# Last tile's feed-forward tail: chunk-by-chunk down projection over four PSUM banks, residual adds, and per-block output stores

A Trainium2 kernel in raw Bass, reviewed for correctness before it was run.

## The reference

~~~python
import numpy as np
import jax
import jax.numpy as jnp
def _softmax(x, axis=-1):
    return jax.nn.softmax(x, axis=axis)
def _gelu(x):
    return jax.nn.gelu(x, approximate=True)
def _silu(x):
    return jax.nn.silu(x)
def _sigmoid(x):
    return jax.nn.sigmoid(x)
def _layernorm(x, axis=-1, eps=1e-05):
    m = jnp.mean(x, axis=axis, keepdims=True)
    v = jnp.var(x, axis=axis, keepdims=True)
    return (x - m) / jnp.sqrt(v + eps)
def _scatter_add(tgt, idx, src, axis=0):
    return tgt.at[idx].add(src)
def _segment_sum(src, seg, n):
    return jax.ops.segment_sum(src, seg, n)
kernel_name = 'mk_xattn_seq_d1_seqx_r8_0bb894'
def setup_inputs(seed: int=0):
    np.random.seed(seed)
    _w = jnp.asarray
    def _rec_inputs():
        import jax
        import jax.numpy as jnp
        _rk = jax.random.key(seed)
        x = -0.0002928 + 1 * jax.random.normal(jax.random.fold_in(_rk, 1), (128, 64, 128), jnp.float32)
        _lenS = 64 - jax.random.randint(jax.random.fold_in(_rk, 7), (128,), 0, max(1, 64 // 4) + 1, jnp.int32)
        _lenS2 = 64 - jax.random.randint(jax.random.fold_in(_rk, 8), (128,), 0, max(1, 64 // 4) + 1, jnp.int32)
        _ctx_768P = jax.random.normal(jax.random.fold_in(_rk, 11), (128, 16, 96), jnp.float32)
        _ctx_768c = jax.random.dirichlet(jax.random.fold_in(_rk, 511), 0.3 * jnp.ones((16,), jnp.float32), (128, 64))
        _ctx_768t = jnp.einsum('bsk,bkd->bsd', _ctx_768c, _ctx_768P)
        _ctx_768t = _ctx_768t * jax.lax.rsqrt(jnp.mean(jnp.square(_ctx_768t)) + 1e-12) * 0.953939
        ctx_768 = -0.00423632 + 0.9977 * (_ctx_768t + 0.3 * jax.random.normal(jax.random.fold_in(_rk, 611), (128, 64, 96), jnp.float32))
        return (x, ctx_768)
    x, ctx_768 = _rec_inputs()
    def _L0_xattn_setup():
        import jax, jax.numpy as jnp
        import numpy as np
        DIM, HEADS, DHEAD, CTX_DIM = (128, 16, 64, 96)
        INNER = HEADS * DHEAD
        FF_HID = 4 * DIM
        EPS = 1e-05
        def _ln(x, g, b):
            mu = jnp.mean(x, axis=-1, keepdims=True)
            var = jnp.mean(jnp.square(x - mu), axis=-1, keepdims=True)
            return (x - mu) * jax.lax.rsqrt(var + EPS) * g + b
        def _attn(x, ctx, Wq, Wk, Wv, Wo, bo):
            b, n, _ = x.shape
            m = ctx.shape[1]
            q = (x @ Wq).reshape(b, n, HEADS, DHEAD)
            k = (ctx @ Wk).reshape(b, m, HEADS, DHEAD)
            v = (ctx @ Wv).reshape(b, m, HEADS, DHEAD)
            scale = DHEAD ** (-0.5)
            sim = jnp.einsum('bihd,bjhd->bhij', q, k) * scale
            attn = jax.nn.softmax(sim, axis=-1)
            out = jnp.einsum('bhij,bjhd->bihd', attn, v).reshape(b, n, INNER)
            return out @ Wo + bo
        key = jax.random.key(seed)
        ks = jax.random.split(key, 24)
        def w(k, shape, fan_in):
            return jax.random.normal(k, shape, jnp.float32) * fan_in ** (-0.5)
        inp = {'x': jax.random.normal(ks[0], (2, 256, DIM), jnp.float32), 'context': jax.random.normal(ks[1], (2, 77, CTX_DIM), jnp.float32), 'Wq1': w(ks[2], (DIM, INNER), DIM), 'Wk1': w(ks[3], (DIM, INNER), DIM), 'Wv1': w(ks[4], (DIM, INNER), DIM), 'Wo1': w(ks[5], (INNER, DIM), INNER), 'bo1': jnp.zeros((DIM,), jnp.float32), 'Wq2': w(ks[6], (DIM, INNER), DIM), 'Wk2': w(ks[7], (CTX_DIM, INNER), CTX_DIM), 'Wv2': w(ks[8], (CTX_DIM, INNER), CTX_DIM), 'Wo2': w(ks[9], (INNER, DIM), INNER), 'bo2': jnp.zeros((DIM,), jnp.float32), 'Wp': w(ks[10], (DIM, 2 * FF_HID), DIM), 'bp': jnp.zeros((2 * FF_HID,), jnp.float32), 'W2': w(ks[11], (FF_HID, DIM), FF_HID), 'b2': jnp.zeros((DIM,), jnp.float32), 'g1': jnp.ones((DIM,), jnp.float32), 'be1': jnp.zeros((DIM,), jnp.float32), 'g2': jnp.ones((DIM,), jnp.float32), 'be2': jnp.zeros((DIM,), jnp.float32), 'g3': jnp.ones((DIM,), jnp.float32), 'be3': jnp.zeros((DIM,), jnp.float32)}
        return inp
    _L0_xattn_all = _L0_xattn_setup()
    _L0_xattn_in = {k: v for k, v in _L0_xattn_all.items() if k in ('Wq1', 'Wk1', 'Wv1', 'Wo1', 'bo1', 'Wq2', 'Wk2', 'Wv2', 'Wo2', 'bo2', 'Wp', 'bp', 'W2', 'b2', 'g1', 'be1', 'g2', 'be2', 'g3', 'be3')}
    del _L0_xattn_all
    return {'x': x, 'ctx_768': ctx_768, 'L0_xattn_Wq1': _L0_xattn_in['Wq1'], 'L0_xattn_Wk1': _L0_xattn_in['Wk1'], 'L0_xattn_Wv1': _L0_xattn_in['Wv1'], 'L0_xattn_Wo1': _L0_xattn_in['Wo1'], 'L0_xattn_bo1': _L0_xattn_in['bo1'], 'L0_xattn_Wq2': _L0_xattn_in['Wq2'], 'L0_xattn_Wk2': _L0_xattn_in['Wk2'], 'L0_xattn_Wv2': _L0_xattn_in['Wv2'], 'L0_xattn_Wo2': _L0_xattn_in['Wo2'], 'L0_xattn_bo2': _L0_xattn_in['bo2'], 'L0_xattn_Wp': _L0_xattn_in['Wp'], 'L0_xattn_bp': _L0_xattn_in['bp'], 'L0_xattn_W2': _L0_xattn_in['W2'], 'L0_xattn_b2': _L0_xattn_in['b2'], 'L0_xattn_g1': _L0_xattn_in['g1'], 'L0_xattn_be1': _L0_xattn_in['be1'], 'L0_xattn_g2': _L0_xattn_in['g2'], 'L0_xattn_be2': _L0_xattn_in['be2'], 'L0_xattn_g3': _L0_xattn_in['g3'], 'L0_xattn_be3': _L0_xattn_in['be3']}
def reference(x, ctx_768, L0_xattn_Wq1, L0_xattn_Wk1, L0_xattn_Wv1, L0_xattn_Wo1, L0_xattn_bo1, L0_xattn_Wq2, L0_xattn_Wk2, L0_xattn_Wv2, L0_xattn_Wo2, L0_xattn_bo2, L0_xattn_Wp, L0_xattn_bp, L0_xattn_W2, L0_xattn_b2, L0_xattn_g1, L0_xattn_be1, L0_xattn_g2, L0_xattn_be2, L0_xattn_g3, L0_xattn_be3):
    import jax
    import jax.numpy as jnp
    def _L0_xattn_ref(x, context, Wq1, Wk1, Wv1, Wo1, bo1, Wq2, Wk2, Wv2, Wo2, bo2, Wp, bp, W2, b2, g1, be1, g2, be2, g3, be3):
        import jax, jax.numpy as jnp
        import numpy as np
        DIM, HEADS, DHEAD, CTX_DIM = (128, 16, 64, 96)
        INNER = HEADS * DHEAD
        FF_HID = 4 * DIM
        EPS = 1e-05
        def _ln(x, g, b):
            mu = jnp.mean(x, axis=-1, keepdims=True)
            var = jnp.mean(jnp.square(x - mu), axis=-1, keepdims=True)
            return (x - mu) * jax.lax.rsqrt(var + EPS) * g + b
        def _attn(x, ctx, Wq, Wk, Wv, Wo, bo):
            b, n, _ = x.shape
            m = ctx.shape[1]
            q = (x @ Wq).reshape(b, n, HEADS, DHEAD)
            k = (ctx @ Wk).reshape(b, m, HEADS, DHEAD)
            v = (ctx @ Wv).reshape(b, m, HEADS, DHEAD)
            scale = DHEAD ** (-0.5)
            sim = jnp.einsum('bihd,bjhd->bhij', q, k) * scale
            attn = jax.nn.softmax(sim, axis=-1)
            out = jnp.einsum('bhij,bjhd->bihd', attn, v).reshape(b, n, INNER)
            return out @ Wo + bo
        h = _ln(x, g1, be1)
        x = _attn(h, h, Wq1, Wk1, Wv1, Wo1, bo1) + x
        h = _ln(x, g2, be2)
        x = _attn(h, context, Wq2, Wk2, Wv2, Wo2, bo2) + x
        h = _ln(x, g3, be3)
        y = h @ Wp + bp
        a, gate = (y[..., :FF_HID], y[..., FF_HID:])
        x = a * jax.nn.gelu(gate, approximate=False) @ W2 + b2 + x
        return x
    x = _L0_xattn_ref(x, ctx_768, L0_xattn_Wq1, L0_xattn_Wk1, L0_xattn_Wv1, L0_xattn_Wo1, L0_xattn_bo1, L0_xattn_Wq2, L0_xattn_Wk2, L0_xattn_Wv2, L0_xattn_Wo2, L0_xattn_bo2, L0_xattn_Wp, L0_xattn_bp, L0_xattn_W2, L0_xattn_b2, L0_xattn_g1, L0_xattn_be1, L0_xattn_g2, L0_xattn_be2, L0_xattn_g3, L0_xattn_be3)
    return x
_drawn_inputs = setup_inputs
def setup_inputs(seed=0):
    import zlib
    import numpy as np
    out = dict(_drawn_inputs(seed))
    spreads = {'L0_xattn_bo1': (0.0, 0.1),
     'L0_xattn_bo2': (0.0, 0.1),
     'L0_xattn_bp': (0.0, 0.1),
     'L0_xattn_b2': (0.0, 0.1),
     'L0_xattn_g1': (1.0, 0.2),
     'L0_xattn_be1': (0.0, 0.1),
     'L0_xattn_g2': (1.0, 0.2),
     'L0_xattn_be2': (0.0, 0.325),
     'L0_xattn_g3': (1.0, 0.2),
     'L0_xattn_be3': (0.0, 0.1)}
    factors = {}
    for name, (base, spread) in spreads.items():
        noise = np.random.default_rng([zlib.crc32(name.encode()), seed]).standard_normal(out[name].shape)
        drawn = base * np.exp(spread * noise) if base else spread * noise
        out[name] = jnp.asarray(drawn.astype(out[name].dtype))
    for name, factor in factors.items():
        out[name] = (out[name] * factor).astype(out[name].dtype)
    return out
~~~

## The kernel before

This version passed the check below.

~~~python
from contextlib import ExitStack
import concourse.bass as bass
from concourse import mybir
ALU = mybir.AluOpType
ACT = mybir.ActivationFunctionType
F32 = mybir.dt.float32
F32R = mybir.dt.float32r
AX_X = mybir.AxisListType.X
P = 128
SEQ = 64
DH = 64
HEADS = 16
CTX = 96
FF = 512
EPS = 1e-5
SCALE = DH ** -0.5
TOK = 512
PAIRS = TOK // P
HALF = HEADS // 2
HP = HALF // 2
STEPS = 2 * 2 * PAIRS
BLOCKS = STEPS // PAIRS
FFC = FF // P
LN1_AT, LN2_AT, LN3_AT = PAIRS, 2 * PAIRS, 0
FF_AT = PAIRS
GELU_AT = FF_AT + FFC
TURN_BY_DVE = GELU_AT + 1
DOWN_AT = 11
def wait(eng, sem, value):
    if not (isinstance(value, int) and value <= 0):
        eng.wait_ge(sem, value)
def f32(ap):
    return ap.bitcast(F32)
def block_kernel(nc, x, ctxT, wqT, wkT, wv, wo, bo, wp, bp, w2, b2, ln_g, ln_b, out):
    n_tiles = x.shape[0] // TOK
    assert ctxT.shape == (n_tiles, CTX, TOK) and n_tiles >= 4
    with ExitStack() as stack:
        def sb(name, shape, dt=F32):
            return stack.enter_context(nc.sbuf_tensor(name, shape, dt))
        def pb(name, shape):
            return stack.enter_context(nc.psum_tensor(name, shape, F32))
        def sem(name):
            return stack.enter_context(nc.semaphore(name))
        m_hi = [sb(f"m{a}_hi", [P, HEADS, P], F32R) for a in (1, 2)]
        m_lo = [sb(f"m{a}_lo", [P, HEADS, P], F32R) for a in (1, 2)]
        wv_hi = [sb(f"wv{a}_hi", [P, HEADS * DH], F32R) for a in (1, 2)]
        wv_lo = [sb(f"wv{a}_lo", [P, HEADS * DH], F32R) for a in (1, 2)]
        wo_sb = [sb(f"wo{a}_sb", [P, HEADS // 2, P]) for a in (1, 2)]
        wp_hi = sb("wp_hi", [P, 2 * FF], F32R)
        wp_lo = sb("wp_lo", [P, 2 * FF], F32R)
        w2_sb = sb("w2_sb", [P, FFC, P])
        bo_sb = [sb(f"bo{a}_sb", [P, P]) for a in (1, 2)]
        b2_sb = sb("b2_sb", [P, P])
        bp_sb = sb("bp_sb", [P, 2 * FFC])
        g_sb = sb("g_sb", [P, 3])
        be_sb = sb("be_sb", [P, 3])
        ident = sb("ident", [P, P])
        minus_half = sb("minus_half", [P, 1])
        eps_sb = sb("eps_sb", [P, 1])
        x_in = sb("x_in", [P, PAIRS, P])
        x_bo1 = sb("x_bo1", [P, PAIRS, P])
        x1 = sb("x1", [P, PAIRS, P])
        x1_bo2 = sb("x1_bo2", [P, PAIRS, P])
        x2 = sb("x2", [P, PAIRS, P])
        x2_b2 = sb("x2_b2", [P, PAIRS, P])
        y_out = sb("y_out", [P, PAIRS, P])
        z = sb("z", [P, 2, P])
        stats = sb("stats", [P, 6])
        mean_var = [sb(f"mean_var{k}", [P, 2, 2]) for k in (1, 2, 3)]
        var_eps = [sb(f"var_eps{k}", [P, 2]) for k in (1, 2, 3)]
        rstd = [sb(f"rstd{k}", [P, 2]) for k in (1, 2, 3)]
        h1, h2, h3 = (sb(f"h{k}", [P, TOK]) for k in (1, 2, 3))
        h1_hi, h1_lo = sb("h1_hi", [P, TOK], F32R), sb("h1_lo", [P, TOK], F32R)
        h3_hi, h3_lo = sb("h3_hi", [P, TOK], F32R), sb("h3_lo", [P, TOK], F32R)
        c_in = sb("c_in", [P, TOK])
        c_hi, c_lo = sb("c_hi", [P, TOK], F32R), sb("c_lo", [P, TOK], F32R)
        gate = sb("gate", [P, FFC, TOK])
        up = sb("up", [P, FFC, TOK])
        keys = sb("keys", [P, 2, HALF, TOK])
        values = sb("values", [P, 2, PAIRS, HALF * DH])
        probs = sb("probs", [P, 4, HP, P])
        probsT = sb("probsT", [P, 2, HP, P])
        attnT = sb("attnT", [P, 2, HP, 2, SEQ])
        row_max = sb("row_max", [P, 2, 2 * HP])
        row_sum = sb("row_sum", [P, 2, 2 * HP])
        row_inv = sb("row_inv", [P, 2, 2 * HP])
        scores_ps = pb("scores_ps", [P, 512])
        turn_ps = pb("turn_ps", [P, HP, P])
        attn_ps = pb("attn_ps", [P, 2, 512])
        key_ps = [pb(f"key_ps{i}", [P, 512]) for i in range(2)]
        value_ps = pb("value_ps", [P, 512])
        ln_ps = pb("ln_ps", [P, 512])
        proj_ps = attn_ps[:, 0, 256:384]
        down_ps = ln_ps[:, 256:384]
        W = HEADS * DH
        raw = [keys[:, a, :, :].rearrange("p h t -> p (h t)") for a in (0, 1)]
        wqT_raw = [r[:, 0:W].rearrange("p (c n) -> p c n", n=P) for r in raw]
        cdim = [P, CTX]
        wkT_raw = [r[:, W:W + HEADS // 2 * n].rearrange("p (c n) -> p c n", n=n) for r, n in zip(raw, cdim)]
        wv_raw = [raw[0][:, 2 * W:3 * W], gate[:, :, :].rearrange("p c t -> p (c t)")[:, 0:W]]
        wp_raw = up[:, :, :].rearrange("p c t -> p (c t)")[:, 0:2 * FF]
        banks = [scores_ps[:, :], turn_ps[:, :, :].rearrange("p a b -> p (a b)"), attn_ps[:, 0, :],
                 attn_ps[:, 1, :]]
        qk_loaded = [sem(f"qk_loaded{a}") for a in (1, 2)]
        v_loaded = [sem(f"v_loaded{a}") for a in (1, 2)]
        p_loaded = sem("p_loaded")
        ln_loaded = sem("ln_loaded")
        bo1_loaded = sem("bo1_loaded")
        small_loaded = sem("small_loaded")
        out_w_loaded = sem("out_w_loaded")
        const_made = sem("const_made")
        m_full = sem("m_full")
        w_hi_done = sem("w_hi_done")
        w_lo_done = sem("w_lo_done")
        x_loaded = sem("x_loaded")
        ctx_loaded = sem("ctx_loaded")
        stored = sem("stored")
        stat_done = [sem(f"stat_done{k}") for k in (1, 2, 3)]
        raw_stat = sem("raw_stat")
        eps_added = sem("eps_added")
        rstd_done = [sem(f"rstd_done{k}") for k in (1, 2, 3)]
        z_done = [sem(f"z_done{k}") for k in (1, 2, 3)]
        turned = [sem(f"ln_turned{k}") for k in (1, 2, 3)]
        h_done = [sem(f"h_done{k}") for k in (1, 2, 3)]
        hi_done = [sem(f"hi_done{k}") for k in (1, 2, 3)]
        lo_done = [sem(f"lo_done{k}") for k in (1, 2, 3)]
        c_hi_done = sem("c_hi_done")
        c_lo_done = sem("c_lo_done")
        key_full = sem("key_full")
        key_done = sem("key_done")
        value_full = sem("value_full")
        value_done = sem("value_done")
        scores_full = sem("scores_full")
        max_done = sem("max_done")
        sub_done = sem("sub_done")
        exp_done = sem("exp_done")
        sum_done = sem("sum_done")
        inv_done = sem("inv_done")
        probs_done = sem("probs_done")
        turn_full = sem("turn_full")
        probsT_done = sem("probsT_done")
        attn_full = sem("attn_full")
        attnT_done = sem("attnT_done")
        proj_full = sem("proj_full")
        res_done = sem("res_done")
        x_bo1_done = sem("x_bo1_done")
        x1_bo2_done = sem("x1_bo2_done")
        x2_b2_done = sem("x2_b2_done")
        gate_full = sem("gate_full")
        gate_done = sem("gate_done")
        up_full = sem("up_full")
        up_done = sem("up_done")
        gelu_done = sem("gelu_done")
        gated = sem("gated")
        down_full = sem("down_full")
        out_done = sem("out_done")
        LN, SMALL, OUT_W = 16 * 2, 16 * 3, 16 * 3
        M_BANKS = 4
        WV_PART, WP_PART = [M_BANKS + 1, 2 * M_BANKS + 2], 2 * M_BANKS + 3
        def windows_from_1(eng, window):
            window(1, True, True, True)
            with eng.Fori(2, n_tiles - 1) as T:
                window(T, True, True, True)
            window(n_tiles - 1, True, True, False)
            window(n_tiles, True, False, False)
        FIRST_LN, FIRST_PROJ = range(LN1_AT - 1, LN1_AT + PAIRS + 1), range(STEPS - PAIRS, STEPS)
        FIRST_TURN, FIRST_SPLIT = LN1_AT, LN1_AT + 1
        WV2_AFTER, WP_AFTER = PAIRS - 2, 2 * PAIRS
        def ln_item(s, prev, cur, nxt):
            for k, at, off, on in ((1, LN1_AT, 1, nxt), (2, LN2_AT, 0, cur), (3, LN3_AT, -1, prev)):
                if on and at <= s < at + PAIRS:
                    return k, s - at, off
            return None
        def ln_item_next(s, prev, cur, nxt):
            if s == STEPS - 1:
                return (3, 0, 0) if cur else None
            return ln_item(s + 1, prev, cur, nxt)
        def eps_count(T, s, prev, cur, nxt):
            in_window = sum(ln_item_next(q, prev, cur, nxt) is not None for q in range(s + 1))
            if isinstance(T, int):
                before = {-1: 0, 0: PAIRS}.get(T, PAIRS + (2 * PAIRS + 1) + 3 * PAIRS * (T - 1))
                if T == n_tiles:
                    before -= PAIRS
            else:
                before = PAIRS + (2 * PAIRS + 1) - 3 * PAIRS + 3 * PAIRS * T
            return before + in_window
        block = stack.enter_context(nc.Block())
        @block.sync
        def _(sp):
            def load_x(t):
                wait(sp, z_done[0], PAIRS * t)
                wait(sp, x_bo1_done, PAIRS * t)
                sp.dma_start(x_in[:, :, :], x[bass.ts(t, TOK), :].rearrange("(c p) d -> p c d", p=P))\
                    .then_inc(x_loaded, 16)
            def load_ctx(t):
                wait(sp, c_lo_done, t)
                sp.dma_start(c_in[0:CTX, :], ctxT[bass.ts(t, 1), :, :].rearrange("a c t -> c (a t)"))\
                    .then_inc(ctx_loaded, 16)
            def store(t):
                sp.wait_ge(out_done, PAIRS * t + PAIRS)
                sp.dma_start(out[bass.ts(t, TOK), :].rearrange("(c p) d -> p c d", p=P), y_out[:, :, :])\
                    .then_inc(stored, 16)
            load_x(0)
            for a in range(2):
                sp.dma_start(wqT_raw[a], wqT[a].rearrange("(c p) n -> p c n", p=P)).then_inc(qk_loaded[a], 16)
                sp.dma_start(wkT_raw[a], wkT[a].rearrange("(c p) n -> p c n", p=P)).then_inc(qk_loaded[a], 16)
                sp.dma_start(wv_raw[a][0:cdim[a], :], wv[a]).then_inc(v_loaded[a], 16)
            sp.dma_start(wp_raw, wp).then_inc(p_loaded, 16)
            load_ctx(0)
            load_x(1)
            load_ctx(1)
            with sp.Fori(2, n_tiles) as t:
                load_x(t)
                load_ctx(t)
                store(t - 2)
            for t in (n_tiles - 2, n_tiles - 1):
                store(t)
            sp.wait_ge(stored, 16 * n_tiles)
        @block.gpsimd
        def _(pool):
            pool.memset(minus_half[:, :], -0.5).then_inc(const_made, 1)
            pool.memset(ident[:, :], 0.0).then_inc(const_made, 1)
            pool.memset(eps_sb[:, :], EPS).then_inc(const_made, 1)
            pool.wait_ge(const_made, 3)
            pool.affine_select(out=ident[:, :], in_=ident[:, :], compare_op=ALU.not_equal, fill=1.0, base=0,
                               pattern=[[-1, P]], channel_multiplier=1).then_inc(const_made, 1)
            pool.wait_ge(const_made, 4)
            def window(T, prev, cur, nxt, steps=range(STEPS)):
                for s in steps:
                    G = STEPS * T + s
                    if item := ln_item_next(s, prev, cur, nxt):
                        k, i, off = item
                        n = PAIRS * (T + off) + i
                        wait(pool, stat_done[k - 1], n + 1)
                        slot = i % 2
                        pool.tensor_tensor(var_eps[k - 1][:, slot:slot + 1], mean_var[k - 1][:, slot, 1:2],
                                           eps_sb[:, :], ALU.add).then_inc(eps_added, 1)
                        wait(pool, eps_added, eps_count(T, s, prev, cur, nxt))
                        pool.tensor_tensor(rstd[k - 1][:, slot:slot + 1], var_eps[k - 1][:, slot:slot + 1],
                                           minus_half[:, :], ALU.pow).then_inc(rstd_done[k - 1], 1)
                    if prev and s < PAIRS:
                        n = PAIRS * (T - 1) + s
                        cols = slice(s * P, (s + 1) * P)
                        wait(pool, hi_done[2], n + 1)
                        pool.tensor_tensor(h3_lo[:, cols], h3[:, cols], f32(h3_hi[:, cols]), ALU.subtract)\
                            .then_inc(lo_done[2], 1)
                        wait(pool, res_done, STEPS * (T - 1) + 3 * PAIRS + s + 1)
                        pool.tensor_tensor(x2_b2[:, s, :], x2[:, s, :], b2_sb[:, :], ALU.add)\
                            .then_inc(x2_b2_done, 1)
                    if nxt and LN1_AT <= s < LN1_AT + PAIRS:
                        i = s - LN1_AT
                        wait(pool, x_loaded, 16 * (T + 2))
                        wait(pool, res_done, STEPS * T + i + 1)
                        pool.tensor_tensor(x_bo1[:, i, :], x_in[:, i, :], bo_sb[0][:, :], ALU.add)\
                            .then_inc(x_bo1_done, 1)
                    if nxt and LN1_AT < s <= LN1_AT + PAIRS:
                        i = s - LN1_AT - 1
                        cols = slice(i * P, (i + 1) * P)
                        wait(pool, hi_done[0], PAIRS * (T + 1) + i + 1)
                        pool.tensor_tensor(h1_lo[:, cols], h1[:, cols], f32(h1_hi[:, cols]), ALU.subtract)\
                            .then_inc(lo_done[0], 1)
                    if cur and s == 2:
                        wait(pool, c_hi_done, T + 1)
                        pool.tensor_tensor(c_lo[0:CTX, :], c_in[0:CTX, :], f32(c_hi[0:CTX, :]), ALU.subtract)\
                            .then_inc(c_lo_done, 1)
                    if cur and LN2_AT <= s < LN2_AT + PAIRS:
                        i = s - LN2_AT
                        wait(pool, res_done, STEPS * T + PAIRS + i + 1)
                        pool.tensor_tensor(x1_bo2[:, i, :], x1[:, i, :], bo_sb[1][:, :], ALU.add)\
                            .then_inc(x1_bo2_done, 1)
                    if prev and cur and GELU_AT < s <= GELU_AT + 2:
                        wait(pool, gelu_done, T)
                        wait(pool, up_done, FFC * T)
                        for j in range(2 * (s - GELU_AT - 1), 2 * (s - GELU_AT)):
                            pool.tensor_tensor(up[:, j, :], up[:, j, :], gate[:, j, :], ALU.mult)\
                                .then_inc(gated, 1)
            window(-1, False, False, True, range(FIRST_LN.start, FIRST_TURN))
            pool.wait_ge(bo1_loaded, 16)
            window(-1, False, False, True, range(FIRST_TURN, FIRST_LN.stop))
            pool.wait_ge(small_loaded, SMALL)
            window(0, False, True, True)
            windows_from_1(pool, window)
        @block.scalar
        def _(act):
            act.dma_start(g_sb[:, :], ln_g).then_inc(ln_loaded, 16)
            act.dma_start(be_sb[:, :], ln_b).then_inc(ln_loaded, 16)
            act.dma_start(bo_sb[0][:, :], bo[0].partition_broadcast(P)).then_inc(bo1_loaded, 16)
            act.dma_start(bp_sb[:, :], bp).then_inc(small_loaded, 16)
            for dst, src in ((bo_sb[1], bo[1]), (b2_sb, b2)):
                act.dma_start(dst[:, :], src.partition_broadcast(P)).then_inc(small_loaded, 16)
            for a in range(2):
                act.dma_start(wo_sb[a][:, :, :], wo[a].rearrange("(c p) n -> p c n", p=P))\
                    .then_inc(out_w_loaded, 16)
            act.dma_start(w2_sb[:, :, :], w2.rearrange("(c p) n -> p c n", p=P)).then_inc(out_w_loaded, 16)
            def m_high_part(a, n):
                heads = m_hi[a][0:cdim[a], :, :].rearrange("p (c q) n -> p c q n", q=2)
                par, c = n // 2, n % 2
                act.wait_ge(m_full, M_BANKS * a + n + 1)
                act.activation(heads[:, 4 * c:4 * c + 4, par, :],
                               banks[n][0:cdim[a], :].rearrange("p (c n) -> p c n", n=P),
                               ACT.Copy, scale=SCALE).then_inc(w_hi_done, 1)
            def wv_high_part(a):
                act.wait_ge(v_loaded[a], 16)
                act.activation(wv_hi[a][0:cdim[a], :], wv_raw[a][0:cdim[a], :], ACT.Copy).then_inc(w_hi_done, 1)
            def window(T, prev, cur, nxt, steps=range(STEPS)):
                for s in steps:
                    G = STEPS * T + s
                    lagged = cur if s >= 2 else prev
                    if lagged and s != TURN_BY_DVE:
                        wait(act, turn_full, G - 1)
                        wait(act, attn_full, G - 3)
                        act.activation(probsT[:, s % 2, :, :], turn_ps[:, :, :], ACT.Copy)\
                            .then_inc(probsT_done, 1)
                    j = G + PAIRS
                    projecting = cur if s < STEPS - PAIRS else nxt
                    buf = (s // PAIRS + 1) % 2
                    def key_copy(u):
                        wait(act, key_full, 2 * j + u + 1)
                        act.activation(keys[:, buf, 2 * (s % PAIRS) + u, :], key_ps[u][:, :], ACT.Copy)\
                            .then_inc(key_done, 1)
                    if projecting:
                        if s % PAIRS == 0:
                            wait(act, scores_full, j - PAIRS)
                        key_copy(0)
                    if prev and s < PAIRS:
                        cols = slice(s * P, (s + 1) * P)
                        wait(act, h_done[2], PAIRS * (T - 1) + s + 1)
                        act.activation(h3_hi[:, cols], h3[:, cols], ACT.Copy).then_inc(hi_done[2], 1)
                    if nxt and LN1_AT < s <= LN1_AT + PAIRS:
                        i = s - LN1_AT - 1
                        cols = slice(i * P, (i + 1) * P)
                        wait(act, h_done[0], PAIRS * (T + 1) + i + 1)
                        act.activation(h1_hi[:, cols], h1[:, cols], ACT.Copy).then_inc(hi_done[0], 1)
                    if lagged:
                        wait(act, attn_full, G - 1)
                        wait(act, proj_full, G - 3)
                        act.activation(attnT[:, s % 2, :, :, :].rearrange("p h b q -> p b h q"),
                                       attn_ps[:, :, 0:HP * SEQ].rearrange("p b (h q) -> p b h q", q=SEQ),
                                       ACT.Copy).then_inc(attnT_done, 1)
                    if projecting:
                        key_copy(1)
                        wait(act, value_full, j + 1)
                        wait(act, attn_full, j - 2 * PAIRS + 1)
                        act.activation(values[:, buf, s % PAIRS, :], value_ps[:, :], ACT.Copy)\
                            .then_inc(value_done, 1)
                    if cur:
                        wait(act, sub_done, G + 1)
                        e = probs[:, s % 4, :, :]
                        act.activation(e, e, ACT.Exp).then_inc(exp_done, 1)
                    if cur and s == 1:
                        wait(act, ctx_loaded, 16 * (T + 1))
                        act.activation(c_hi[0:CTX, :], c_in[0:CTX, :], ACT.Copy).then_inc(c_hi_done, 1)
                    if prev and FF_AT <= s < FF_AT + FFC:
                        i = s - FF_AT
                        wait(act, gate_full, FFC * (T - 1) + i + 1)
                        wait(act, gated, FFC * (T - 1))
                        act.activation(gate[:, i, :], key_ps[0][:, :], ACT.Identity if cur else ACT.Gelu,
                                       bias=bp_sb[:, FFC + i:FFC + i + 1]).then_inc(gate_done, 1)
                    if prev and cur and s == GELU_AT:
                        wait(act, gate_done, FFC * T)
                        act.activation(gate[:, :, :], gate[:, :, :], ACT.Gelu).then_inc(gelu_done, 1)
            for s in FIRST_LN:
                window(-1, False, False, True, (s,))
                if s >= FIRST_SPLIT:
                    m_high_part(0, s - FIRST_SPLIT)
            wv_high_part(0)
            for n, s in enumerate(FIRST_PROJ):
                window(-1, False, False, True, (s,))
                m_high_part(1, n)
            for s in range(STEPS):
                window(0, False, True, True, (s,))
                if s == WV2_AFTER:
                    wv_high_part(1)
                if s == WP_AFTER:
                    act.wait_ge(p_loaded, 16)
                    act.activation(wp_hi[:, :], wp_raw, ACT.Copy).then_inc(w_hi_done, 1)
            act.wait_ge(small_loaded, SMALL)
            windows_from_1(act, window)
        @block.vector
        def _(dve):
            def low_part(n, dst, src, hi, rows):
                dve.wait_ge(w_hi_done, n)
                dve.tensor_tensor(dst[0:rows, :], src[0:rows, :], f32(hi[0:rows, :]), ALU.subtract)\
                    .then_inc(w_lo_done, 1)
            def m_low_part(a, n):
                hi = f32(m_hi[a][0:cdim[a], :, :]).rearrange("p (c q) n -> p c q n", q=2)
                lo = m_lo[a][0:cdim[a], :, :].rearrange("p (c q) n -> p c q n", q=2)
                par, c = n // 2, n % 2
                dve.wait_ge(w_hi_done, (M_BANKS + 1) * a + n + 1)
                dve.scalar_tensor_tensor(out=lo[:, 4 * c:4 * c + 4, par, :],
                                         in0=banks[n][0:cdim[a], :].rearrange("p (c n) -> p c n", n=P),
                                         scalar=SCALE, in1=hi[:, 4 * c:4 * c + 4, par, :],
                                         op0=ALU.mult, op1=ALU.subtract).then_inc(w_lo_done, 1)
            def wv_low_part(a):
                low_part(WV_PART[a], wv_lo[a], wv_raw[a], wv_hi[a], cdim[a])
            def ln_out(k, i, off, T, h):
                wait(dve, turned[k - 1], PAIRS * (T + off) + i + 1)
                dve.tensor_scalar(h[:, i * P:(i + 1) * P], ln_ps[:, 0:P], g_sb[:, k - 1:k], be_sb[:, k - 1:k],
                                  ALU.mult, ALU.add).then_inc(h_done[k - 1], 1)
            def window(T, prev, cur, nxt, steps=range(STEPS)):
                for s in steps:
                    G = STEPS * T + s
                    if cur if s >= 3 else prev:
                        q = (s - 3) % STEPS
                        t = T if s >= 3 else T - 1
                        i = q % PAIRS
                        wait(dve, proj_full, G - 2)
                        if q // PAIRS == 0:
                            wait(dve, x_bo1_done, PAIRS * t + i + 1)
                            wait(dve, x1_bo2_done, PAIRS * (t - 1) + i + 1)
                            dst, src = x1[:, i, :], x_bo1[:, i, :]
                        elif q // PAIRS == 1:
                            dst, src = x1[:, i, :], x1[:, i, :]
                        elif q // PAIRS == 2:
                            wait(dve, x1_bo2_done, PAIRS * t + i + 1)
                            wait(dve, x2_b2_done, PAIRS * (t - 1) + i + 1)
                            dst, src = x2[:, i, :], x1_bo2[:, i, :]
                        else:
                            dst, src = x2[:, i, :], x2[:, i, :]
                        if q // PAIRS % 2:
                            wait(dve, res_done, G - 3 - PAIRS + 1)
                        dve.tensor_tensor(dst, proj_ps, src, ALU.add).then_inc(res_done, 1)
                    if prev and DOWN_AT < s <= DOWN_AT + PAIRS:
                        i = s - DOWN_AT - 1
                        wait(dve, down_full, PAIRS * (T - 1) + i + 1)
                        wait(dve, x2_b2_done, PAIRS * (T - 1) + i + 1)
                        if i == 0:
                            wait(dve, stored, 16 * (T - 1))
                        dve.tensor_tensor(y_out[:, i, :], down_ps, x2_b2[:, i, :], ALU.add).then_inc(out_done, 1)
                    item = ln_item(s, prev, cur, nxt)
                    if item and item[0] != 1:
                        ln_out(*item, T, h2 if item[0] == 2 else h3)
                    after = ln_item_next(s, prev, cur, nxt)
                    if after:
                        k, i, off = after
                        n = PAIRS * (T + off) + i
                        src = (x_in, x1, x2)[k - 1][:, i, :]
                        if k == 1:
                            wait(dve, x_loaded, 16 * (T + 2))
                        else:
                            wait(dve, res_done, G - 2)
                        dve.bn_stats(stats[:, :], src).then_inc(raw_stat, 1)
                    if cur and s == TURN_BY_DVE:
                        wait(dve, turn_full, G - 1)
                        wait(dve, attn_full, G - 3)
                        dve.tensor_copy(probsT[:, s % 2, :, :], turn_ps[:, :, :]).then_inc(probsT_done, 1)
                    if cur if s >= 1 else prev:
                        e = probs[:, (s - 1) % 4, :, :].rearrange("p h (b k) -> p (h b) k", k=SEQ)
                        r = (s - 1) % 2
                        wait(dve, exp_done, G)
                        if after:
                            wait(dve, raw_stat, eps_count(T, s, prev, cur, nxt))
                        dve.tensor_reduce(row_sum[:, r, :], e, AX_X, ALU.add).then_inc(sum_done, 1)
                    elif after:
                        wait(dve, raw_stat, eps_count(T, s, prev, cur, nxt))
                    if after:
                        dve.bn_aggr(mean_var[k - 1][:, i % 2, :], stats[:, :]).then_inc(stat_done[k - 1], 1)
                    if cur if s >= 1 else prev:
                        wait(dve, sum_done, G)
                        dve.reciprocal(row_inv[:, r, :], row_sum[:, r, :]).then_inc(inv_done, 1)
                        wait(dve, inv_done, G)
                        dve.tensor_tensor(e, e, row_inv[:, r, :].unsqueeze(2).to_broadcast([P, 2 * HP, SEQ]),
                                          ALU.mult).then_inc(probs_done, 1)
                    if after:
                        wait(dve, rstd_done[k - 1], n + 1)
                        if i >= 2:
                            wait(dve, turned[k - 1], n - 1)
                        dve.tensor_scalar(z[:, i % 2, :], src, mean_var[k - 1][:, i % 2, 0:1],
                                          rstd[k - 1][:, i % 2:i % 2 + 1], ALU.subtract, ALU.mult)\
                            .then_inc(z_done[k - 1], 1)
                    if cur:
                        sc = scores_ps[:, :].rearrange("p (g k) -> p g k", k=SEQ)
                        e = probs[:, s % 4, :, :].rearrange("p h (b k) -> p (h b) k", k=SEQ)
                        r = s % 2
                        wait(dve, scores_full, G + 1)
                        dve.tensor_reduce(row_max[:, r, :], sc, AX_X, ALU.max).then_inc(max_done, 1)
                        wait(dve, max_done, G + 1)
                        wait(dve, turn_full, G - 3)
                        dve.tensor_tensor(e, sc, row_max[:, r, :].unsqueeze(2).to_broadcast([P, 2 * HP, SEQ]),
                                          ALU.subtract).then_inc(sub_done, 1)
                    if item and item[0] == 1:
                        ln_out(*item, T, h1)
                    if prev and FF_AT <= s < FF_AT + FFC:
                        i = s - FF_AT
                        wait(dve, up_full, FFC * (T - 1) + i + 1)
                        if cur:
                            dve.tensor_scalar(up[:, i, :], key_ps[1][:, :], bp_sb[:, i:i + 1], None, ALU.add)\
                                .then_inc(up_done, 1)
                        else:
                            wait(dve, gate_done, FFC * (T - 1) + i + 1)
                            dve.scalar_tensor_tensor(out=up[:, i, :], in0=key_ps[1][:, :],
                                                     scalar=bp_sb[:, i:i + 1], in1=gate[:, i, :], op0=ALU.add,
                                                     op1=ALU.mult).then_inc(up_done, 1)
            for s in FIRST_LN:
                if s == FIRST_TURN:
                    dve.wait_ge(ln_loaded, LN)
                window(-1, False, False, True, (s,))
                if s >= FIRST_SPLIT:
                    m_low_part(0, s - FIRST_SPLIT)
            wv_low_part(0)
            for n in range(M_BANKS):
                m_low_part(1, n)
            for s in range(STEPS):
                window(0, False, True, True, (s,))
                if s == WV2_AFTER:
                    wv_low_part(1)
                if s == WP_AFTER:
                    low_part(WP_PART, wp_lo, wp_raw, wp_hi, P)
            dve.wait_ge(small_loaded, SMALL)
            windows_from_1(dve, window)
        @block.tensor
        def _(pe):
            def build_m(a, n):
                par, c = n // 2, n % 2
                rows = slice(par * DH, (par + 1) * DH)
                pe.wait_ge(qk_loaded[a], 32)
                if a == 1:
                    pe.wait_ge(w_lo_done, n + 1)
                for q in range(4):
                    mm = pe.matmul(banks[n][0:cdim[a], q * P:(q + 1) * P], wkT_raw[a][rows, 4 * c + q, :],
                                   wqT_raw[a][rows, 4 * c + q, :], start=True, stop=True)
                mm.then_inc(m_full, 1)
            def split_product(dst, w_hi, w_lo, v_hi, v_lo):
                pe.matmul(dst, w_hi, v_hi, start=True, stop=False)
                pe.matmul(dst, w_hi, v_lo, start=False, stop=False)
                return pe.matmul(dst, w_lo, v_hi, start=False, stop=True)
            def attn_waits(G):
                wait(pe, probsT_done, G - 1)
                wait(pe, value_done, G - 1)
                wait(pe, attnT_done, G - 2)
                wait(pe, res_done, G - 2)
            def window(T, prev, cur, nxt, steps=range(STEPS)):
                for s in steps:
                    G = STEPS * T + s
                    item = ln_item(s, prev, cur, nxt)
                    if item:
                        k, i, off = item
                        n = PAIRS * (T + off) + i
                        wait(pe, z_done[k - 1], n + 1)
                        if i > 0:
                            wait(pe, h_done[k - 1], n)
                        elif k == 3:
                            wait(pe, h_done[1], PAIRS * T)
                            wait(pe, out_done, PAIRS * (T - 1))
                        elif k == 2 and nxt:
                            wait(pe, h_done[0], PAIRS * (T + 2))
                        else:
                            wait(pe, h_done[2], PAIRS * T)
                        pe.transpose(ln_ps[:, 0:P], z[:, i % 2, :], ident[:, :]).then_inc(turned[k - 1], 1)
                    lagged = cur if s >= 2 else prev
                    if lagged:
                        wait(pe, probs_done, G - 1)
                        wait(pe, probsT_done, G - 2)
                        for hp in range(HP):
                            mm = pe.transpose(turn_ps[:, hp, :], probs[:, (s - 2) % 4, hp, :], ident[:, :])
                        mm.then_inc(turn_full, 1)
                    j = G + PAIRS
                    projecting = cur if s < STEPS - PAIRS else nxt
                    nb = (s // PAIRS + 1) % BLOCKS
                    a, half = nb // 2, nb % 2
                    rows = cdim[a]
                    src_hi, src_lo = ((h1_hi, h1_lo), (c_hi, c_lo))[a]
                    def key_unit(u):
                        head = half * HALF + 2 * (s % PAIRS) + u
                        wait(pe, key_done, 2 * j + u - 1)
                        if prev and FF_AT < s <= FF_AT + FFC:
                            wait(pe, (gate_done, up_done)[u], FFC * (T - 1) + s - FF_AT)
                        split_product(key_ps[u][:, :], m_hi[a][0:rows, head, :], m_lo[a][0:rows, head, :],
                                      src_hi[0:rows, :], src_lo[0:rows, :]).then_inc(key_full, 1)
                    if projecting:
                        if s == STEPS - PAIRS:
                            wait(pe, lo_done[0], PAIRS * (T + 2))
                        if s == PAIRS:
                            wait(pe, c_lo_done, T + 1)
                        key_unit(0)
                    if cur:
                        blk, i = s // PAIRS, s % PAIRS
                        if i == 0:
                            wait(pe, key_done, 2 * (G + PAIRS))
                        h = h1 if blk < 2 else h2
                        if blk == 2:
                            wait(pe, h_done[1], PAIRS * T + i + 1)
                        wait(pe, sub_done, G)
                        dst = scores_ps[:, :].rearrange("p (h b k) -> p h b k", b=2, k=SEQ)
                        by_head = keys[:, blk % 2, :, :].rearrange("p (h q) t -> p h q t", q=2)
                        for b in range(2):
                            cols = slice(i * P + b * SEQ, i * P + (b + 1) * SEQ)
                            for par in range(2):
                                if lagged and (b, par) == (1, 1):
                                    attn_waits(G)
                                mm = pe.matmul(dst[par * SEQ:(par + 1) * SEQ, :, b, :], h[:, cols],
                                               by_head[:, :, par, cols], start=True, stop=True)
                        mm.then_inc(scores_full, 1)
                    if lagged:
                        buf = (s - 2) % STEPS // PAIRS % 2
                        pair = (s - 2) % PAIRS
                        if not cur:
                            attn_waits(G)
                        for hp in range(HP):
                            for b, par in ((0, 0), (1, 1), (1, 0), (0, 1)):
                                keys_of = slice(b * SEQ, (b + 1) * SEQ)
                                h = 2 * hp + par
                                mm = pe.matmul(attn_ps[par * DH:(par + 1) * DH, b, hp * SEQ:(hp + 1) * SEQ],
                                               values[keys_of, buf, pair, h * DH:(h + 1) * DH],
                                               probsT[keys_of, s % 2, hp, par * SEQ:(par + 1) * SEQ],
                                               start=True, stop=True)
                        mm.then_inc(attn_full, 1)
                    if projecting:
                        key_unit(1)
                        tok = slice(s % PAIRS * P, (s % PAIRS + 1) * P)
                        cols = slice(half * HALF * DH, (half + 1) * HALF * DH)
                        wait(pe, value_done, j)
                        split_product(value_ps[:, :], src_hi[0:rows, tok], src_lo[0:rows, tok],
                                      wv_hi[a][0:rows, cols], wv_lo[a][0:rows, cols]).then_inc(value_full, 1)
                    if prev and FF_AT <= s < FF_AT + FFC:
                        i = s - FF_AT
                        if i == 0:
                            wait(pe, lo_done[2], PAIRS * T)
                        for u, c, full, done in ((0, FFC + i, gate_full, gate_done), (1, i, up_full, up_done)):
                            wait(pe, key_done, 2 * j + u + 1 if cur else 2 * STEPS * n_tiles)
                            wait(pe, done, FFC * (T - 1) + i)
                            ps = key_ps[u]
                            cols = slice(c * P, (c + 1) * P)
                            split_product(ps[:, :], wp_hi[:, cols], wp_lo[:, cols], h3_hi[:, :], h3_lo[:, :])\
                                .then_inc(full, 1)
                    if prev and DOWN_AT <= s < DOWN_AT + PAIRS:
                        i = s - DOWN_AT
                        if i == 0:
                            wait(pe, *((gated, FFC * T) if cur else (up_done, FFC * T)))
                            wait(pe, h_done[1], PAIRS * (T + 1) if cur else PAIRS * T)
                        wait(pe, out_done, PAIRS * (T - 1) + i)
                        for c in range(FFC):
                            mm = pe.matmul(down_ps, up[:, c, i * P:(i + 1) * P], w2_sb[:, c, :],
                                           start=(c == 0), stop=(c == FFC - 1))
                        mm.then_inc(down_full, 1)
                    if lagged:
                        blk = (s - 2) % STEPS // PAIRS
                        wait(pe, attnT_done, G - 1)
                        for hp in range(HP):
                            mm = pe.matmul(proj_ps, attnT[:, s % 2, hp, :, :].rearrange("p b q -> p (b q)"),
                                           wo_sb[blk // 2][:, blk % 2 * HP + hp, :],
                                           start=(hp == 0), stop=(hp == HP - 1))
                        mm.then_inc(proj_full, 1)
            pe.wait_ge(const_made, 4)
            for n in range(M_BANKS):
                window(-1, False, False, True, (FIRST_TURN + n,))
                build_m(0, n)
            for n in range(M_BANKS):
                build_m(1, n)
            pe.wait_ge(w_lo_done, WV_PART[0])
            window(-1, False, False, True, FIRST_PROJ)
            pe.wait_ge(w_lo_done, WV_PART[1] - 1)
            pe.wait_ge(out_w_loaded, OUT_W)
            window(0, False, True, True, range(PAIRS))
            pe.wait_ge(w_lo_done, WV_PART[1])
            window(0, False, True, True, range(PAIRS, STEPS))
            pe.wait_ge(w_lo_done, WP_PART)
            windows_from_1(pe, window)
def kernel(x, ctx_768, L0_xattn_Wq1, L0_xattn_Wk1, L0_xattn_Wv1, L0_xattn_Wo1, L0_xattn_bo1, L0_xattn_Wq2,
           L0_xattn_Wk2, L0_xattn_Wv2, L0_xattn_Wo2, L0_xattn_bo2, L0_xattn_Wp, L0_xattn_bp, L0_xattn_W2,
           L0_xattn_b2, L0_xattn_g1, L0_xattn_be1, L0_xattn_g2, L0_xattn_be2, L0_xattn_g3, L0_xattn_be3):
    import numpy as np
    import concourse.bacc as bacc
    from concourse.bass_utils import run_bass_kernel_spmd
    x = np.asarray(x)
    n_tok = x.shape[0] * x.shape[1]
    def col(*vs):
        return np.stack([np.asarray(v) for v in vs], axis=1)
    arrays = {
        "x": x.reshape(n_tok, P),
        "ctxT": np.asarray(ctx_768).reshape(n_tok // TOK, TOK, CTX).transpose(0, 2, 1),
        "wq1T": np.asarray(L0_xattn_Wq1).T, "wq2T": np.asarray(L0_xattn_Wq2).T,
        "wk1T": np.asarray(L0_xattn_Wk1).T, "wk2T": np.asarray(L0_xattn_Wk2).T,
        "wv1": np.asarray(L0_xattn_Wv1), "wv2": np.asarray(L0_xattn_Wv2),
        "wo1": np.asarray(L0_xattn_Wo1), "wo2": np.asarray(L0_xattn_Wo2),
        "bo1": np.asarray(L0_xattn_bo1), "bo2": np.asarray(L0_xattn_bo2),
        "wp": np.asarray(L0_xattn_Wp), "bp": np.asarray(L0_xattn_bp).reshape(2 * FFC, P).T,
        "w2": np.asarray(L0_xattn_W2), "b2": np.asarray(L0_xattn_b2),
        "ln_g": col(L0_xattn_g1, L0_xattn_g2, L0_xattn_g3),
        "ln_b": col(L0_xattn_be1, L0_xattn_be2, L0_xattn_be3),
    }
    arrays = {f"in_{k}": np.ascontiguousarray(v) for k, v in arrays.items()}
    nc = bacc.Bacc("TRN2", target_bir_lowering=False, num_devices=1)
    d = {k[3:]: nc.dram_tensor(k, v.shape, mybir.dt.from_np(v.dtype), kind="ExternalInput").ap()
         for k, v in arrays.items()}
    out = nc.dram_tensor("out_y", (n_tok, P), F32, kind="ExternalOutput").ap()
    block_kernel(nc, d["x"], d["ctxT"], [d["wq1T"], d["wq2T"]], [d["wk1T"], d["wk2T"]], [d["wv1"], d["wv2"]],
                 [d["wo1"], d["wo2"]], [d["bo1"], d["bo2"]], d["wp"], d["bp"], d["w2"], d["b2"], d["ln_g"],
                 d["ln_b"], out)
    r = run_bass_kernel_spmd(nc, [arrays], core_ids=[0])
    return r.results[0]["out_y"].reshape(x.shape)
~~~

## The change

By the feed-forward steps of the draining window after the last tile there is no attention work left, so the down projection need not wait for all four feed-forward chunks. Each chunk of `up` is multiplied by its slice of `w2_sb` as soon as it is ready, accumulating four 128-token blocks side by side in four PSUM banks that are idle by then. VectorE then adds `x2_b2` block by block, and SP stores each 128-row block as soon as it is done, which shortens the tail. Earlier windows keep the old path under `prev and cur`.

~~~diff
--- before.py
+++ after.py
@@ -91,8 +91,9 @@
         value_ps = pb("value_ps", [P, 512])
         ln_ps = pb("ln_ps", [P, 512])
         proj_ps = attn_ps[:, 0, 256:384]
         down_ps = ln_ps[:, 256:384]
+        last_down_ps = [down_ps, scores_ps[:, 0:P], turn_ps[:, 0, :], value_ps[:, 0:P]]
         W = HEADS * DH
         raw = [keys[:, a, :, :].rearrange("p h t -> p (h t)") for a in (0, 1)]
         wqT_raw = [r[:, 0:W].rearrange("p (c n) -> p c n", n=P) for r in raw]
         cdim = [P, CTX]
@@ -212,11 +213,14 @@
             with sp.Fori(2, n_tiles) as t:
                 load_x(t)
                 load_ctx(t)
                 store(t - 2)
-            for t in (n_tiles - 2, n_tiles - 1):
-                store(t)
-            sp.wait_ge(stored, 16 * n_tiles)
+            store(n_tiles - 2)
+            for i in range(PAIRS):
+                sp.wait_ge(out_done, PAIRS * (n_tiles - 1) + i + 1)
+                rows = (n_tiles - 1) * TOK + i * P
+                sp.dma_start(out[rows:rows + P, :], y_out[:, i, :]).then_inc(stored, 16)
+            sp.wait_ge(stored, 16 * (n_tiles - 1 + PAIRS))
         @block.gpsimd
         def _(pool):
             pool.memset(minus_half[:, :], -0.5).then_inc(const_made, 1)
             pool.memset(ident[:, :], 0.0).then_inc(const_made, 1)
@@ -419,9 +423,17 @@
                             dst, src = x2[:, i, :], x2[:, i, :]
                         if q // PAIRS % 2:
                             wait(dve, res_done, G - 3 - PAIRS + 1)
                         dve.tensor_tensor(dst, proj_ps, src, ALU.add).then_inc(res_done, 1)
-                    if prev and DOWN_AT < s <= DOWN_AT + PAIRS:
+                    if not cur and s == FF_AT + FFC:
+                        for i in range(PAIRS):
+                            wait(dve, down_full, PAIRS * (T - 1) + i + 1)
+                            if i == 0:
+                                wait(dve, x2_b2_done, PAIRS * T)
+                                wait(dve, stored, 16 * (T - 1))
+                            dve.tensor_tensor(y_out[:, i, :], last_down_ps[i], x2_b2[:, i, :], ALU.add)\
+                                .then_inc(out_done, 1)
+                    if prev and cur and DOWN_AT < s <= DOWN_AT + PAIRS:
                         i = s - DOWN_AT - 1
                         wait(dve, down_full, PAIRS * (T - 1) + i + 1)
                         wait(dve, x2_b2_done, PAIRS * (T - 1) + i + 1)
                         if i == 0:
@@ -622,13 +634,26 @@
                             ps = key_ps[u]
                             cols = slice(c * P, (c + 1) * P)
                             split_product(ps[:, :], wp_hi[:, cols], wp_lo[:, cols], h3_hi[:, :], h3_lo[:, :])\
                                 .then_inc(full, 1)
-                    if prev and DOWN_AT <= s < DOWN_AT + PAIRS:
+                    if not cur and FF_AT < s <= FF_AT + FFC:
+                        i = s - FF_AT - 1
+                        if i == 0:
+                            wait(pe, h_done[2], PAIRS * T)
+                            wait(pe, sub_done, STEPS * T)
+                            wait(pe, probsT_done, STEPS * T)
+                            wait(pe, value_done, STEPS * T)
+                        wait(pe, up_done, FFC * (T - 1) + i + 1)
+                        for p in range(PAIRS):
+                            mm = pe.matmul(last_down_ps[p], up[:, i, p * P:(p + 1) * P], w2_sb[:, i, :],
+                                           start=(i == 0), stop=(i == FFC - 1))
+                            if i == FFC - 1:
+                                mm.then_inc(down_full, 1)
+                    if prev and cur and DOWN_AT <= s < DOWN_AT + PAIRS:
                         i = s - DOWN_AT
                         if i == 0:
-                            wait(pe, *((gated, FFC * T) if cur else (up_done, FFC * T)))
-                            wait(pe, h_done[1], PAIRS * (T + 1) if cur else PAIRS * T)
+                            wait(pe, gated, FFC * T)
+                            wait(pe, h_done[1], PAIRS * (T + 1))
                         wait(pe, out_done, PAIRS * (T - 1) + i)
                         for c in range(FFC):
                             mm = pe.matmul(down_ps, up[:, c, i * P:(i + 1) * P], w2_sb[:, c, :],
                                            start=(c == 0), stop=(c == FFC - 1))
~~~

## The check

The check is the build for the chip, then a run in the instruction-level simulator with its race detector on. The run must end, and the outputs must be finite and agree with the reference within bounds. The ways it can end:

A. it passes
B. a data race: two accesses to the same memory (SBUF, PSUM or DRAM) that nothing orders, a PSUM bank conflict among them
C. a semaphore race: a wait that different increments can meet, or an increment or clear that is not ordered with a wait and can change what the wait sees
D. deadlock or hang: instructions wait on each other for ever, whether the build finds the cycle, the simulator stops, or the run times out
E. NaN or inf turns up in an output or on the way
F. wrong values: finite, but they differ from the reference by more than the check allows
G. a read of memory that was never written or still holds another tile's data, or an access out of bounds
H. the build refuses the kernel: no space, an operand or instruction that the hardware rules do not allow, or a check of the builder such as low-precision accumulation
I. the chip stops the program with an error

## The review, before the run

**Which windows run the new code.** This is the least trusted place. The old branch began `if prev and DOWN_AT <= s`. The new ones begin `if not cur and FF_AT < s <= FF_AT + FFC` (PE) and `if not cur and s == FF_AT + FFC` (DVE), with no `prev`. Two windows have `cur` false: `window(n_tiles, True, False, False)`, which is meant, and the prologue `window(-1, False, False, True, ...)`.

With FF_AT = FFC = 4, the PE branch covers s = 5..8. The PE prologue calls `window(-1, ..., (FIRST_TURN + n,))` for s = 4, 5, 6, 7, so the branch fires at s = 5, 6, 7 (i = 0, 1, 2). The DVE prologue walks `FIRST_LN` = 3..8, so its branch fires at s = 8.

**Waits there at T = -1.** The PE waits are `PAIRS * T` = -4, `STEPS * T` = -16 and `FFC * (T - 1) + i + 1` = -7, -6, -5. The helper `wait` drops every value at or below 0. The DVE waits are -7..-4 for `down_full`, -4 for `x2_b2_done` and -32 for `stored`, so all are dropped. Nothing orders this work.

**What it touches in the prologue:**
- `up[:, i, ...]` is `wp_raw` at this point, filled by `sp.dma_start(wp_raw, wp).then_inc(p_loaded, 16)`. PE is ordered behind that only much later, at the latest by `w_lo_done, WP_PART`. At s = 5 PE has waited only for `qk_loaded[0]`, and wp is several DMAs further down the SP list.
- `w2_sb` is the last load on the ACT list. PE waits for `out_w_loaded` only before `window(0, ...)`. Both matmul operands therefore race with DMA writes, and may still be unwritten.
- `scores_ps[:, 0:P]` and `turn_ps[:, 0, :]` are parts of `banks[0]` and `banks[1]`. `build_m(0, 0)` has just filled bank 0 for `m_high_part` on ACT and `m_low_part` on DVE. At s = 5 PE writes into it with no wait on either reader.
- `down_ps` is columns 256:384 of `ln_ps`. PE writes it right after the LN1 transpose, while DVE's `ln_out` may be reading columns 0:128 of that bank. The Trainium skill's PSUM page says that two engines on one bank and quadrant collide even at disjoint columns.
- At s = 8 DVE reads `x2_b2`, never written by then, and groups that never got `stop=True`. It also adds 4 to `out_done`, so `store(t)`, waiting for 4t + 4, can pass a whole tile early.

**Intended window, T = n_tiles:**
- Bank reuse is safe. `sub_done` and `probsT_done` at 16T, `value_done` at 16T and `h_done[2]` at 4T free the four banks.
- The four accumulation groups are in four different banks, so one `start=True` does not clear another group.
- Chunk order is safe: PE at step s waits for `up_done` = 4(T-1) + i + 1, which DVE produced at step s - 1. The DVE adds come at s = 8, after its last `up` write at s = 7, so no cycle forms.
- `down_full` would be 4(n-1) from earlier windows plus 4, matching the waits.
- `stored` is n-1 whole stores plus 4 block stores, matching `16 * (n_tiles - 1 + PAIRS)`. The DVE wait of 16(T-1) before it rewrites `y_out` is right.
- Row slices and shapes agree: [128, 128] on both sides.
- Numerics are the same fp32 products with the same chunk order.

**How it shows first.** The prologue matmuls at s = 5 conflict with the pending `wp` and `w2` loads and with the ACT and DVE reads of the M and LN banks. The race detector should stop there. The same instruction may read unwritten `up`, filled with NaN, so an uninitialised read or a NaN report is the main alternative. Wrong values would follow only if neither tripped.

A 2%, B 62%, C 3%, D 1%, E 13%, F 2%, G 14%, H 2%, I 1%

Forecast: B

## The result

The version read memory that it had not written, or went out of bounds.

~~~text
RuntimeError: Attempt to read data for sbuf tensor up (id: 57) accessed memory that's uninitialized
~~~

## The repair

A later version passed the same check. Against the failing version:

~~~diff
--- before.py
+++ after.py
@@ -424,7 +424,7 @@
                         if q // PAIRS % 2:
                             wait(dve, res_done, G - 3 - PAIRS + 1)
                         dve.tensor_tensor(dst, proj_ps, src, ALU.add).then_inc(res_done, 1)
-                    if not cur and s == FF_AT + FFC:
+                    if prev and not cur and s == FF_AT + FFC:
                         for i in range(PAIRS):
                             wait(dve, down_full, PAIRS * (T - 1) + i + 1)
                             if i == 0:
@@ -635,7 +635,7 @@
                             cols = slice(c * P, (c + 1) * P)
                             split_product(ps[:, :], wp_hi[:, cols], wp_lo[:, cols], h3_hi[:, :], h3_lo[:, :])\
                                 .then_inc(full, 1)
-                    if not cur and FF_AT < s <= FF_AT + FFC:
+                    if prev and not cur and FF_AT < s <= FF_AT + FFC:
                         i = s - FF_AT - 1
                         if i == 0:
                             wait(pe, h_done[2], PAIRS * T)
~~~

## Which parts matter

Each of these was run through the same check:

- only the part of the repair at lines 427 to 427 (from `if not cur and s == FF_AT + FFC:`) of the failing version: read memory that it had not written, or went out of bounds, as before
- only the part of the repair at lines 638 to 638 (from `if not cur and FF_AT < s <= FF_AT + FFC:`) of the failing version: read memory that it had not written, or went out of bounds ("RuntimeError: Attempt to read data for psum tensor ln_ps (id: 7) accessed memory that's uninitialized")

## Why

**The lines.** Two new conditions lost the `prev` that the old branch `if prev and DOWN_AT <= s` carried:

- PE: `if not cur and FF_AT < s <= FF_AT + FFC:`
- DVE: `if not cur and s == FF_AT + FFC:`

They were meant for `window(n_tiles, True, False, False)`. The prologue calls `window(-1, False, False, True, ...)`, where `cur` is also false.

**PE.** FF_AT and FFC are both 4, so the branch covers s = 5..8. The prologue runs s = 4, 5, 6, 7 through `(FIRST_TURN + n,)`, so the branch fires at s = 5, 6, 7 with i = 0, 1, 2. With T = -1 its waits are -4, -16, -16, -16 and, for `up_done`, -7, -6, -5. The helper `wait` drops every value at or below 0, so PE goes straight to `pe.matmul(last_down_ps[p], up[:, i, p * P:(p + 1) * P], w2_sb[:, i, :], ...)`.

**What `up` holds then.** Only the load into `wp_raw` can have written it. `wp_raw` is `[:, 0:2 * FF]`, 1024 of the 2048 columns, which is chunks 0 and 1. PE has not waited for that load by s = 5 or s = 6, so those chunks may still be empty. Chunk 2, read at s = 7, has no writer before window 1, however early the load lands. Either case gives the printed message about `up`. The message names no chunk, so the evidence does not settle which read it was.

**DVE.** The prologue's `FIRST_LN` is 3..8, so the branch fires at s = 8. All its waits are at or below 0 too. It reads `last_down_ps[0]`, which is `ln_ps[:, 256:384]`, and `x2_b2`; Pool writes `x2_b2` only under `prev`. This read comes after PE's s = 5 and s = 6 matmuls. DVE's own s = 7 `ln_out` waits for `turned[0]` to reach 4, and PE raises that at s = 7, after those matmuls in its program. That agrees with the run naming `up` first.

**The repair.** It adds `prev and` to both conditions, and the runs of parts show that both lines are needed.

- With only the DVE line repaired, the run fails as before, because PE still reads `up` in the prologue.
- With only the PE line repaired, the fault moves to `ln_ps`. The prologue's transposes write only columns 0:128 of that bank, and now no matmul has put anything in columns 256:384 when DVE reads them.

With both, each branch runs only in the last window, where its waits are positive and name real producers. This is a cure: the stray instructions no longer exist, together with the bank writes and the four stray `out_done` increments they carried.

**Not involved.** The four-bank list `last_down_ps`, the chunk-by-chunk accumulation, the per-block stores, the final `stored` count and the narrowing of the old branches to `prev and cur` are all unchanged in the version that passed.

**Not settled.** The stray matmuls are also unordered with the `wp` and `w2` loads and the ACT and DVE reads of the banks holding M. No run above reports a race, so whether the detector would have named one had the read not stopped the run is not shown.

## On a chip

Yes, by the code: from s = 5 the stray matmuls change `scores_ps` and, from s = 6, `turn_ps` columns that hold M products, and nothing makes ACT and DVE read them first. The four extra `out_done` increments also let `store(0)` pass in window 1, as soon as `load_ctx(2)` has its `c_lo_done` of 2, while tile 0's `y_out` is written only from s = 12 on. The Trainium skill's PSUM page adds that access by two engines to one bank and quadrant at the same time raises a collision error, and nothing here rules that out; none of this was run on a chip.

## The review in hindsight

The review named the cause: both conditions lack `prev`, the prologue fires them, and every wait is dropped at T = -1. It chose another letter. The step that went wrong is "The race detector should stop there", which assumed without support that a race would be reported before an unwritten read, although both come from the same matmuls.

One line on the way is wrong: "`up[:, i, ...]` is `wp_raw` at this point". `wp_raw` takes `[:, 0:2 * FF]`, 1024 columns, while `up` has FFC * TOK = 2048. That is true for i = 0 and 1 only. For i = 2 nothing writes the chunk before the feed-forward of window 1, so the read at s = 7 is of unwritten memory whatever the load's timing.

The review also wrote that DVE reads "`x2_b2`, never written by then", a second read that no timing can save.

The analysis of the last window (bank reuse, group placement, `down_full` and `stored` counts) stands: the version that passed keeps all of it.

## What to carry to other kernels

When a branch is split by flags, list every call of the function with its flag values, the prologue included, and check that each new condition selects only the call it was meant for. A wait helper that drops values at or below 0 can turn a branch in a negative trip into unguarded work, so compute its waits with that trip number. For each operand such work reads, ask which columns any earlier instruction writes at all, since an alias may cover only part of the buffer. Repair each engine's copy of a condition: here one alone left an unwritten read on the other engine.
